# A change to a kernel

A Trainium2 kernel in raw Bass. Each change is traced through the code before it is run; then its result is given, and at the end why.

## The inputs

The reference program's inputs, by name, type and shape:

~~~text
x: float32 [6250, 160]
src: int32 [100000]
dst: int32 [100000]
edge_attr_10: float32 [100000, 10]
edge_attr_12: float32 [100000, 12]
edge_attr_3: float32 [100000, 3]
edge_attr_4: float32 [100000, 4]
edge_attr_64: float32 [100000, 64]
edge_attr_8: float32 [100000, 8]
node_vec1: float32 [6250, 1]
node_vec1_n2: float32 [6250, 1]
node_vec1_n3: float32 [6250, 1]
L0_gnn_W_sc0: float32 [64, 64]
L0_gnn_W_sc1: float32 [32, 32]
L0_gnn_W_l1_0: float32 [64, 64]
L0_gnn_W_l1_1: float32 [32, 32]
L0_gnn_W_fc1: float32 [12, 100]
L0_gnn_W_fc2: float32 [100, 192]
L0_gnn_W_l2_0: float32 [96, 64]
L0_gnn_W_l2_1: float32 [96, 32]
L1_gnn_Ws_sc_a: float32 [64, 64]
L1_gnn_Wv_sc_a: float32 [32, 32]
L1_gnn_Ws_sc_c: float32 [64, 64]
L1_gnn_Wv_sc_c: float32 [32, 32]
L1_gnn_Ws_l1_a: float32 [64, 64]
L1_gnn_Wv_l1_a: float32 [32, 32]
L1_gnn_Ws_l1_c: float32 [64, 64]
L1_gnn_Wv_l1_c: float32 [32, 32]
L1_gnn_W_fc1: float32 [10, 100]
L1_gnn_W_fc2: float32 [100, 192]
L1_gnn_Ws_l2_a: float32 [96, 96]
L1_gnn_Wv_l2_a: float32 [96, 96]
L1_gnn_Ws_l2_c: float32 [96, 96]
L1_gnn_Wv_l2_c: float32 [96, 96]
L1_gnn_Ws_l3: float32 [96, 64]
L1_gnn_Wv_l3: float32 [96, 32]
L2_gnn_W_skip0: float32 [64, 96]
L2_gnn_W_skip1: float32 [32, 32]
L2_gnn_W_nl0: float32 [64, 64]
L2_gnn_W_nl1: float32 [32, 32]
L2_gnn_W_fc1: float32 [64, 64]
L2_gnn_W_fc2: float32 [64, 224]
L2_gnn_W_out_s: float32 [96, 96]
L2_gnn_W_out_v: float32 [128, 32]
L3_gnn_sc_w0: float32 [64, 64]
L3_gnn_sc_w1: float32 [32, 32]
L3_gnn_lin1_w0: float32 [64, 64]
L3_gnn_lin1_w1: float32 [32, 32]
L3_gnn_fc_w1: float32 [8, 64]
L3_gnn_fc_w2: float32 [64, 192]
L3_gnn_lin2_w0: float32 [96, 64]
L3_gnn_lin2_w1: float32 [96, 32]
L3_gnn_lin3_w: float32 [96, 1]
~~~

## The kernel

This version passes the check below. Parts that the changes do not touch are left out, as marked.

~~~python
from contextlib import ExitStack
import numpy as np
import concourse.bass as bass
from concourse import mybir
F32 = mybir.dt.float32
I32 = mybir.dt.int32
BF16 = mybir.dt.bfloat16
U16 = mybir.dt.uint16
ALU = mybir.AluOpType
ACT = mybir.ActivationFunctionType
N = 6250
E = 100000
D = 160
BN = 123
NB = 51
NPAD = BN * NB
LAST = N - (NB - 1) * BN
EC = 782
EPAD = 128 * EC
NOKEY = NPAD - 1
G = 4
GE = 128 * G
NG = 252
ROWS = EPAD + GE
# ... lines 25 to 36 stand in the diff
OUT_SP, OUT_ACT = [(0, 7), (7, 17), (17, 29), (35, 42), (47, NB - 1)], [(29, 35), (42, 47)]
ND, KT = 13, 3
NBK = -(-NB // BLK)
def chunks(c0, n):
    return [(c, min(CHB, c0 + n - c)) for c in range(c0, c0 + n, CHB)]
BCH = [chunks(0, SB0), chunks(SB0 + SLOOP, SB1), chunks(SB0 + 2 * SLOOP + SB1, SB1)]
BL0 = [SB0, SB0 + SLOOP + SB1]
MAGIC = 12582912.0
C_S, C_X = float(np.sin(np.pi / 8)), float(np.cos(np.pi / 8))
R3 = float(np.sqrt(3.0))
LAYERS = [
    dict(t="A", kf=12, c0=0, hid=100, wn=192, vb=96, ch=128, nch=3, scale=float(1 / np.sqrt(12.0)), fn=ACT.Silu),
    dict(t="A", kf=10, c0=12, hid=100, wn=192, vb=96, ch=128, nch=3, scale=1.0, fn=ACT.Silu),
    dict(t="B", kf=64, c0=0, hid=64, wn=224, vb=128, ch=120, nch=4, scale=1.0, fn=ACT.Relu),
    dict(t="A", kf=8, c0=22, hid=64, wn=192, vb=96, ch=128, nch=3, scale=float(1 / np.sqrt(8.0)), fn=ACT.Silu),
]
YC, SRCC, LOCC = 30, 34, 35
SHC, DSTC, LOCB, POSC = 64, 69, 70, 71
_INS = [
    "x", "keya", "keyb", "keyn", "ea", "eb", "e3", "z1", "z2", "z3",
# ... lines 57 to 64 left out
def program(nc, A, out):
    ctx = ExitStack()
    with ctx:
        def sb(name, shape, dt=F32):
            return ctx.enter_context(nc.sbuf_tensor(name, shape, dt))
        def sem(name):
            return ctx.enter_context(nc.semaphore(name))
        TA = nc.dram_tensor("TA", (ROWS, RA), F32).ap()
        TB = nc.dram_tensor("TB", (ROWS, RB), F32).ap()
        PB = nc.dram_tensor("PB", (EPAD, RB - 64), F32).ap()
        HT = nc.dram_tensor("HT", (NPAD, D), F32).ap()
        SC = nc.dram_tensor("SC", (NPAD, 192), F32).ap()
        X = sb("X", [BN, NB, D])
        ACC = sb("ACC", [128, NB * 4 * BN])
        WK = sb("WK", [128, 11736])
        NP = WK[:, 8704:11736]
# ... lines 81 to 83 left out
        ZZ, Z3 = sb("ZZ", [BN, 2, NB]), sb("Z3", [BN, NB])
        Z1, Z2 = ZZ[:, 0, :], ZZ[:, 1, :]
# ... lines 86 to 93 left out
        NI = [sb("NIA", [1, 1], I32), sb("NIB", [1, 1], I32)]
        FLG = sb("FLG", [1, 1], I32)
        WS = [sb("WS0", [64, 128]), sb("WS1", [128, 128]), sb("WS2", [64, 160]), sb("WS3", [64, 128])]
        KV = [sb("KV0", [96, 192]), sb("KV1", [96, 2, 192]), sb("KV2", [96, 192]), sb("KV3", [96, 192])]
        F1 = [sb(f"F1_{l}", [128 if l == 2 else p["kf"], p["hid"]]) for l, p in enumerate(LAYERS)]
        FB = [sb(f"FB{l}", [112 if l == 3 else 6 * p["kf"], p["hid"]], BF16) if l != 2 else None
              for l, p in enumerate(LAYERS)]
        at3 = {0: (24512, 24662), 1: (24762, 24912), 3: (23860, 25012)}
        FP3, FR = {}, {}
        for l, (a3, ar) in at3.items():
            nf, hid = LAYERS[l]["kf"], LAYERS[l]["hid"]
            FP3[l] = [ACC[0:nf, a3 + i * hid // 2:a3 + (i + 1) * hid // 2].bitcast(BF16) for i in range(3)]
            FR[l] = ACC[0:nf, ar:ar + hid]
        identb = sb("identb", [128, 128], BF16)
        F2 = [sb(f"F2_{l}", [128 if l >= 2 else p["hid"], p["wn"]]) for l, p in enumerate(LAYERS)]
        OS = [ACC[0:96, 24000 + o:24000 + o + n] for o, n in ((0, 64), (64, 128), (192, 96), (288, 64))]
        OV = [ACC[0:p, 24352 + o:24352 + o + n] for o, n, p in ((0, 32, 96), (32, 64, 96), (96, 32, 128), (128, 32, 96))]
# ... lines 111 to 115 left out
        ZERO = sb("ZERO", [128, 1])
# ... lines 117 to 119 left out
        keyA, keyB = wk(0, EC).bitcast(I32), wk(EC, EC).bitcast(I32)
        nxt = wk(2 * EC, EC).bitcast(I32)
        rec = wk(3 * EC, EC)
        posA = wk(4 * EC, EC).bitcast(I32)
        sh = wk(5 * EC, 3 * EC).rearrange("p (c k) -> p c k", k=3)
        stage = [wk(8 * EC + i * CHA * RA, CHA * RA) for i in range(2)]
# ... lines 126 to 138 stand in the diff
        at = 0
        def take(n, p=128):
            nonlocal at
            v = WK[0:p, at:at + n]
            at += n
            return v
        r0 = take(8 * G * RB)
# ... lines 146 to 161 left out
        TT = [[r0[:, u * w:(u + 1) * w] for u in range(8)] for w in (G * RA, G * RA, G * RB, G * RA)]
# ... lines 163 to 167 left out
        ga = [ACC[:, NB * 3 * BN + i * G * D:NB * 3 * BN + (i + 1) * G * D] for i in range(2)]
# ... lines 169 to 171 left out
        SL = [tx.rearrange("p t c f -> p (t c f)")[:, u * RB:(u + 2) * RB] for u in range(4)]
# ... lines 173 to 182 left out
        SKE = ACC[0:BN, NB * 3 * BN:NB * 3 * BN + EARLY * D].rearrange("p (j d) -> p j d", j=EARLY)
# ... lines 184 to 188 left out
        RW = [NP[0:96, 1856 + i * 96:1952 + i * 96] for i in range(4)]
        RWT = [NP[0:96, 2368 + i * 96:2464 + i * 96] for i in range(4)]
        RW3s, RW3v = NP[0:96, 2880:2944], NP[0:96, 2944:2976]
# ... lines 192 to 201 left out
        psO = [bank(i) for i in (2, 3, 0, 1)]
        psC = [bank(4), bank(5)]
        nT, nR = [bank(4), bank(5)], [bank(6), bank(7)]
        s_key, s_x, s_w, s_ws, s_sh = (sem(n) for n in ("s_key", "s_x", "s_w", "s_ws", "s_sh"))
        s_g, s_gm = sem("s_g"), sem("s_gm")
        s_d, s_a, s_p = sem("s_d"), sem("s_a"), sem("s_p")
        s_zf = sem("s_zf")
        s_cn, s_cp, s_pos, s_bk = sem("s_cn"), sem("s_cp"), sem("s_pos"), sem("s_bk")
        s_sq, s_sqd, s_shd = sem("s_sq"), sem("s_sqd"), sem("s_shd")
        s_fl, s_gc, s_gi, s_gd, s_gq, s_rk = (sem(n) for n in ("s_fl", "s_gc", "s_gi", "s_gd", "s_gq", "s_rk"))
        s_nx, s_tb, s_free, s_tab = sem("s_nx"), sem("s_tb"), sem("s_free"), sem("s_tab")
# ... lines 213 to 219 stand in the diff
        s_oo, s_xo, s_wz, s_wo, s_ox, s_tl = (sem(n) for n in ("s_oo", "s_xo", "s_wz", "s_wo", "s_ox", "s_tl"))
        s_sk, s_ske, s_skl = [sem(f"s_sk{i}") for i in range(2)], sem("s_ske"), sem("s_skl")
        s_o, s_sg, s_hz = sem("s_o"), sem("s_sg"), sem("s_hz")
        s_an, s_sn = sem("s_an"), sem("s_sn")
        s_az, s_le, s_out = sem("s_az"), sem("s_le"), sem("s_out")
        s_sep, s_xp = sem("s_sep"), sem("s_xp")
        s_rt, s_rc = sem("s_rt"), sem("s_rc")
        class Edge:
            def __init__(self, l):
                self.L = [sem(f"e{l}_L{i}") for i in range(4)]
                self.G = [sem(f"e{l}_G{i}") for i in range(4)]
                self.T, self.E, self.F1, self.S, self.F2, self.M, self.A, self.V, self.D, self.N = (
                    sem(f"e{l}_{n}") for n in ("T", "E", "F1", "S", "F2", "M", "A", "V", "D", "N"))
        EG = [Edge(l) for l in range(4)]
        block = ctx.enter_context(nc.Block())
        NKEYS = 2
        loads = []
        def kron(l, a, col, W):
            t = KV[l][:, a, :] if l == 1 else KV[l][:, :]
            for c in range(3):
                loads.append((t[32 * c:32 * c + 32, col + 32 * c:col + 32 * c + 32], W))
        w = A
        loads += [(WS[0][:, 0:64], w["L0_gnn_W_l1_0"]), (WS[0][:, 64:128], w["L0_gnn_W_sc0"])]
        kron(0, 0, 0, w["L0_gnn_W_l1_1"])
        kron(0, 0, 96, w["L0_gnn_W_sc1"])
        for a, s in enumerate("ac"):
            loads += [(WS[1][64 * a:64 * a + 64, 0:64], w[f"L1_gnn_Ws_l1_{s}"]),
# ... lines 247 to 249 left out
            loads += [(RW[a], w[f"L1_gnn_Ws_l2_{s}"]), (RW[2 + a], w[f"L1_gnn_Wv_l2_{s}"])]
        loads += [(RW3s, w["L1_gnn_Ws_l3"]), (RW3v, w["L1_gnn_Wv_l3"])]
        loads += [(WS[2][:, 0:64], w["L2_gnn_W_nl0"]), (WS[2][:, 64:160], w["L2_gnn_W_skip0"])]
# ... lines 253 to 268 left out
        places = []
        for l, p in enumerate(LAYERS):
            ns = 96 if l == 2 else 64
            for a in range(2 if l == 1 else 1):
# ... lines 273 to 276 left out
                for f0, m, col, nn, src in blocks:
                    for k in range(p["nch"]):
                        x0, x1 = max(f0, k * p["ch"]), min(f0 + m, (k + 1) * p["ch"])
                        if x0 < x1:
                            places.append((WO[l][x0 - k * p["ch"]:x1 - k * p["ch"], k, col:col + nn],
# ... lines 282 to 285 left out
        places.append((WO[3][0:96, 0, 160:161], L3W[:, :]))
        for l in (0, 1, 3):
            nf = LAYERS[l]["kf"]
            for i, k in enumerate((0, 1, 2, 0, 1, 0)):
                places.append((FB[l][nf * i:nf * (i + 1), :], FP3[l][k]))
                if l == 3:
                    places.append((FB[l][64 + nf * i:64 + nf * (i + 1), :], FP3[l][k]))
        def htile(l, j):
            return slice(j * BN, (j + 1) * BN)
# ... lines 295 to 307 left out
                eng.dma_start(SC[htile(ln, j), 0:k], ev[:, 160:160 + k]).then_inc(sm, 16)
        def put(eng, j0, j1):
            eng.wait_ge(s_xo, NB * 3 + j1)
            eng.dma_start(out[j0 * BN:j1 * BN, :].rearrange("(j p) d -> p j d", p=BN), X[:, j0:j1, :]).then_inc(s_out, 16)
        @block.sync
        def _(eng):
# ... lines 314 to 327 stand in the diff
            eng.wait_ge(s_zf, 32)
            k = 0
            v = A["ea"].rearrange("(p c) f -> p (c f)", p=128)
            for c in range(0, EC, CHA):
                if k >= 2:
# ... lines 333 to 341 stand in the diff
                st = t[:, 0:m * RB].rearrange("p (c f) -> p c f", f=RB)
                eng.dma_start(st[:, :, 0:64], ev[:, c:c + m, :] if isinstance(c, int) else ev[:, bass.ds(c, m), :])\
# ... lines 344 to 364 stand in the diff
                n = eng.value_load(NI[b][0:1, 0:1], min_val=NMIN, max_val=NMAX)
                def load(i, u):
                    k = i * 8 if i is n else i * 8 + (u - 3)
                    eng.wait_ge(e.M, 4 if isinstance(i, int) else k)
                    eng.wait_ge(e.N, 4 if isinstance(i, int) else k)
# ... lines 370 to 374 left out
                if l < 2:
                    def slot(i, u):
                        if not isinstance(i, int) or l or u >= 4:
                            eng.wait_ge(s_bs[u % 4], i * 32 + (u // 4 * 16 + 32 * NT0 * l))
                            eng.sem_inc(s_sep, 1)
# ... lines 380 to 387 left out
                    with eng.Fori(1, NT0) as i:
# ... lines 389 to 391 left out
                if l == 3:
                    for u in range(8):
                        load(0, u)
                    eng.wait_ge(s_az, 4)
# ... lines 396 to 411 left out
                eng.sem_inc(s_sep, 1)
                if l < 2:
                    eng.wait_ge(s_le, l + 1)
                    for c, m in BCH[l + 1]:
                        eng.wait_ge(s_free, k - 1)
# ... lines 417 to 433 left out
                if l == 3:
                    eng.sem_inc(s_tl, 1)
# ... lines 436 to 439 left out
            eng.dma_start(out[(NB - 1) * BN:N, :], X[0:LAST, NB - 1, :]).then_inc(s_out, 16)
            eng.wait_ge(s_out, 16 * (len(OUT_SP) + len(OUT_ACT) + 1))
        @block.gpsimd
        def _(eng):
# ... lines 444 to 450 left out
            eng.memset(RSC[96:128, 1:2], float(1 / np.sqrt(2.0))).then_inc(s_g, 1)
# ... lines 452 to 455 left out
            eng.affine_select(out=ident[:, :], in_=ident[:, :], compare_op=ALU.not_equal, fill=1.0, base=0,
                              pattern=[[-1, 128]], channel_multiplier=1).then_inc(s_gm, 1)
            eng.affine_select(out=LT, in_=LT, compare_op=ALU.is_gt, fill=0.0, base=0,
                              pattern=[[1, 128]], channel_multiplier=-1).then_inc(s_gm, 1)
            eng.memset(zero, 0.0).then_inc(s_gm, 1)
            eng.memset(ONE, 1.0).then_inc(s_g, 1)
            for t in WO:
                eng.memset(t[:, :, :], 0.0).then_inc(s_wz, 1)
            eng.memset(ZERO[:, :], 0.0).then_inc(s_wz, 1)
            eng.iota(iota1[:, :], [[1, BN]], base=1, channel_multiplier=0,
                     allow_small_or_imprecise_dtypes=True).then_inc(s_g, 1)
            eng.iota(GI[:, :], [[1, 256]], base=-2, channel_multiplier=0,
                     allow_small_or_imprecise_dtypes=True).then_inc(s_gm, 1)
            k = 0
            def fill(st, sl):
                eng.tensor_copy(st[:, :, SRCC:SRCC + 1].bitcast(I32), keyB[:, sl].unsqueeze(2)).then_inc(s_prep, 1)
                eng.tensor_scalar(st[:, :, LOCC:LOCC + 1], keyA[:, sl].unsqueeze(2), 1.0, None, ALU.add).then_inc(s_prep, 1)
# ... lines 473 to 477 left out
            eng.wait_ge(s_fl, 1)
            flag = eng.value_load(FLG[0:1, 0:1], min_val=0, max_val=EPAD)
            TAv = TA[0:EPAD, :].rearrange("(p c) f -> p (c f)", p=128)
            for case in range(2):
                with eng.If_eq(flag.val, 0) if case == 0 else eng.If_ne(flag.val, 0):
                    if case == 1:
                        eng.wait_ge(s_pos, 1)
                    for k in range(NCHA):
                        eng.wait_ge(s_stg[k % 2], 16 * (k // 2 + 1))
                        st = stage[k % 2][:, 0:CHA * RA].rearrange("p (c f) -> p c f", f=RA)
                        fill(st, slice(k * CHA, (k + 1) * CHA))
# ... lines 489 to 494 left out
                        if k >= 1:
                            eng.wait_ge(s_ra[(k - 1) % 2], 16 * ((k - 1) // 2 + 1) * (1 if case == 0 else CHA))
                            eng.sem_inc(s_free, 1)
                    k = NCHA - 1
                    eng.wait_ge(s_ra[k % 2], 16 * (k // 2 + 1) * (1 if case == 0 else CHA))
                    eng.sem_inc(s_free, 1)
            eng.wait_ge(s_zf, 32)
            eng.sem_inc(s_tab, 1)
# ... lines 503 to 505 left out
            def move(cs, stg):
                nonlocal k
                for n, (c, m) in enumerate(cs):
                    stg_[k % 2] += 32
                    eng.wait_ge(s_stg[k % 2], stg_[k % 2])
                    st = stg[k % 2][:, 0:m * RB].rearrange("p (c f) -> p c f", f=RB)
                    place(TB, lambda q: st[:, q, POSC:POSC + 1].bitcast(I32), st, s_rb[k % 2])
                    cnt[k % 2] += 16 * m
                    if n >= 1:
                        eng.wait_ge(s_rb[(k - 1) % 2], cnt[(k - 1) % 2])
                        eng.sem_inc(s_free, 1)
                    k += 1
                eng.wait_ge(s_rb[(k - 1) % 2], cnt[(k - 1) % 2])
                eng.sem_inc(s_free, 1)
            move(BCH[0], stage)
# ... lines 521 to 531 stand in the diff
                        eng.wait_ge(s_bs[u], 32 * NT0 * 2)
                    eng.sem_inc(s_tab, 1)
                eng.wait_ge(s_bk, NKEYS)
                n = eng.value_load(NI[b][0:1, 0:1], min_val=NMIN, max_val=NMAX)
                eng.wait_ge(s_xn, NB * (l + 1))
                for x in range(NEV):
                    eng.wait_ge(s_hd[x], all_stored(l)[x])
                def follow(i, u):
                    eng.wait_ge(e.A, i * 8 + (u + 1))
                    eng.sem_inc(s_sep, 1)
                def gather(i, u, first=False):
# ... lines 543 to 545 left out
                    eng.sem_inc(s_sep, 1)
                    if first:
                        follow(i, u)
                    for t in range(G):
                        eng.indirect_dma_start(
                            out=GB[l][u % 4][:, t, :], out_offset=None, in_=HT[:, :],
                            in_offset=bass.IndirectOffsetOnAxis(ap=idx[:, t, vc:vc + 1].bitcast(I32), axis=0))\
                           .then_inc(e.G[u % 4], 16)
                def scatter(i, u):
                    st = SL[u % 4][:, 0:RB].rearrange("p (c f) -> p c f", f=RB)
                    eng.wait_ge(s_bl[u % 4], i * 64 + (u // 4 * 32 + 64 * NT0 * l + 32))
                    eng.sem_inc(s_sep, 1)
                    if u % 2 == 0:
                        follow(i, u)
                    place(TB, lambda q: st[:, q, POSC:POSC + 1].bitcast(I32), st, s_bs[u % 4])
                eng.wait_ge(s_az, l + 1)
                if l < 2:
                    with eng.Fori(0, NT0) as i:
# ... lines 564 to 566 left out
                with eng.Fori(NT0 if l < 2 else 0, n) as i:
                    for u in range(8):
                        gather(i, u, u % 2 == 0)
                if l == 2:
                    m = p["nch"] * BN
                    for j in range(NB):
                        eng.wait_ge(s_oo, l * NB + j + 1)
                        x = eng.memset(ACC[:, j * m:(j + 1) * m], 0.0)
                    x.then_inc(s_az, 1)
                if l == 3:
                    eng.wait_ge(s_tl, 1)
                    eng.wait_ge(s_le, 4)
                    eng.dma_start(SKL, SC[EARLY * BN:NPAD, 0:160].rearrange("(j p) d -> p j d", p=BN)).then_inc(s_skl, 16)
        @block.tensor
        def _(eng):
# ... lines 582 to 593 stand in the diff
                eng.matmul(psC[1][:, 1:2], ONE[0:NB, :], GRP, start=True, stop=True).then_inc(s_gi, 1)
                eng.wait_ge(s_gd, b + 1)
                eng.matmul(psC[0][:, 0:256], ONE[0:NB, :], CMP, start=True, stop=True)
                eng.matmul(psC[0][:, 256:512], DDB, CMP, start=True, stop=True).then_inc(s_gq, 1)
            eng.wait_ge(s_w, 16 * len(loads))
            for i in range(4):
# ... lines 600 to 606 left out
            def phase(lo, ln):
# ... lines 608 to 646 left out
                ch, nch = (LAYERS[lo or 0][x] for x in ("ch", "nch"))
# ... lines 648 to 662 left out
                if lo is not None:
                    eng.wait_ge(s_wo, 16 * len(places))
# ... lines 665 to 674 left out
            eng.wait_ge(s_ws, 1)
            eng.wait_ge(s_bk, NKEYS)
            phase(None, 0)
            for l, p in enumerate(LAYERS):
                kf_, hid, wn, ch, nch = (p[x] for x in ("kf", "hid", "wn", "ch", "nch"))
# ... lines 680 to 685 left out
                eng.wait_ge(s_bk, NKEYS)
                n = eng.value_load(NI[b][0:1, 0:1], min_val=NMIN, max_val=NMAX)
                def tfeat(i, u, d):
# ... lines 689 to 699 left out
                    eng.sem_inc(s_sep, 1)
# ... lines 701 to 715 left out
                def edge_f1(i, u, d):
# ... lines 717 to 720 left out
                    eng.sem_inc(s_sep, 1)
# ... lines 722 to 746 left out
                def edge_a(i, u):
# ... lines 748 to 756 left out
                    m.then_inc(e.A, 1)
                eng.wait_ge(s_wo, 16 * len(places))
# ... lines 759 to 769 left out
                eng.wait_ge(s_az, l + 1)
                for q in range(2):
                    eng.matmul(psA[q][0:ch, 0:nch * BN], ACC[0:1, 0:ch], ACC[0:1, 0:nch * BN], start=True, stop=True)\
                       .then_inc(e.A, 1)
# ... lines 774 to 784 left out
                eng.wait_ge(e.F1, n * 8 + 2)
                eng.wait_ge(e.F2, n * 8 + 2)
                eng.wait_ge(e.E, n * 8 + 2)
                eng.wait_ge(e.S, n * 8 + 2)
                eng.wait_ge(s_le, l + 1)
                phase(l, l + 1 if l < 3 else None)
# ... lines 791 to 798 stand in the diff
                def root(k):
                    eng.wait_ge(s_ve, ln * NBK + k + 1)
                    sl = slice(k * BLK, min(NB, (k + 1) * BLK))
                    eng.activation(VE[:, sl], VE[:, sl], ACT.Sqrt).then_inc(s_sd, 1)
                def hid_(j):
                    base = ln * NB
# ... lines 805 to 807 left out
                    elif j >= 4:
                        eng.wait_ge(s_tp, base + j - 3)
                    elif ln:
# ... lines 811 to 813 left out
                    eng.activation(h[j % 4], X[:, j, :], ACT.Relu, bias=NM[:, j:j + 1], scale=RS[:, j:j + 1])\
                       .then_inc(s_h, 1)
                def evac(j):
# ... lines 817 to 823 left out
                    eng.activation(EVL[ln][j % NEV][:, 0:w], nR[j % 2][0:BN, 0:w], ACT.Copy,
                                   scale=Z1[:, j:j + 1] if ln in (0, 3) else 1.0).then_inc(s_ev, 1)
# ... lines 826 to 830 left out
                def clear(j):
                    if j == 0:
                        eng.wait_ge(s_wz, 5)
# ... lines 834 to 839 left out
                    if j == NB - 1:
                        x.then_inc(s_az, 1)
                def spare(j):
                    eng.wait_ge(s_oo, lo * NB + j + 1)
                    eng.activation(OUTB[:, j, :], psO[j % 4][0:BN, 0:161], ACT.Copy).then_inc(s_ox, 1)
                def wave(k):
                    eng.wait_ge(s_an, k + 1)
                    sl = slice(*LASTB[k])
# ... lines 848 to 850 left out
                for t in range(NB + (LAG + 1 if ln is not None else 0)):
                    n = t - LAG
                    if lo == 3:
                        spare(t)
                        for k, (j0, j1) in enumerate(LASTB):
# ... lines 856 to 869 left out
                        if n >= 2 and ln < 3:
                            store(eng, ln, n - 2)
                if ln is not None and ln < 3:
                    store(eng, ln, NB - 1)
                if lo == 3:
# ... lines 875 to 880 stand in the diff
                e, b = EG[l], 0 if p["t"] == "A" else 1
                eng.wait_ge(s_bk, NKEYS)
                n = eng.value_load(NI[b][0:1, 0:1], min_val=NMIN, max_val=NMAX)
                def edge_e(i, u, d):
                    g, q = u + d, (u + d) % 2
# ... lines 886 to 888 left out
                    if l < 2:
                        m = eng.activation(ET[q].bitcast(BF16)[0:6 * kf_, 0:GE], psT[q][0:6 * kf_, :], ACT.Copy)
                    elif l == 2:
                        m = eng.activation(ET[q][:, 0:256], psU[q], ACT.Copy)
                    else:
                        m = eng.activation(ET[q].bitcast(BF16)[:, 0:256], psV[q], ACT.Copy)
# ... lines 895 to 911 left out
                def edge_n(i, u):
                    q = u % 2
                    R, y1 = (RB, SHC) if l == 2 else (RA, YC + 1)
# ... lines 915 to 936 left out
        def _(eng):
            own = 0
            def v(ins):
                nonlocal own
                own += 1
                ins.then_inc(s_d, 1)
                return own
            def w_(k=None):
                eng.wait_ge(s_d, own if k is None else k)
            eng.wait_ge(s_key, 32)
            eng.wait_ge(s_nx, 16)
            v(eng.memset(z16, 0.0))
            def rank(ps, b, sm):
                k = 0
                v_ = 0
                for q in range(NB):
                    t = (cum, kf)[q % 2]
                    eng.tensor_tensor_scan(t, masks[:, q, :], z16, OFF[:, q:q + 1], ALU.add, ALU.add).then_inc(sm, 1)
                    v_ += 1
                    eng.wait_ge(sm, v_)
                    eng.copy_predicated(pos, masks[:, q, :].bitcast(U16), t).then_inc(sm, 1)
# ... lines 958 to 985 stand in the diff
                v(eng.tensor_tensor_scan(INC, psO[1][:, 0:NB], pos[:, 0:NB], 0.0, ALU.add, ALU.add))
                w_()
                v(eng.tensor_tensor(OFF, INC, psO[1][:, 0:NB], ALU.subtract))
# ... lines 989 to 995 stand in the diff
                v(eng.tensor_scalar(NGF, psC[1][0:1, 1:2], 3.5, 0.125, ALU.add, ALU.mult))
                w_()
                v(eng.tensor_scalar(CMP, GI[0:NB, :], ICC, None, ALU.is_ge))
                v(eng.tensor_copy(DDB, DD.to_broadcast([NB, 128])))
# ... lines 1000 to 1046 stand in the diff
            r96 = float(1 / np.sqrt(96.0))
            def mul(t, c):
                v(eng.tensor_scalar(t, t, float(c), None, ALU.mult))
            mul(WS[0][:, 0:64], 1 / 8)
            mul(WS[0][:, 64:128], C_S / 8)
            mul(KV[0][:, 0:96], r32)
# ... lines 1053 to 1058 left out
            v(eng.tensor_scalar(OS[0], OS[0], RSC[0:96, 0:1], float(c), ALU.mult, ALU.mult))
# ... lines 1060 to 1063 left out
            v(eng.tensor_scalar(OS[3], OS[3], RSC[0:96, 0:1], float(c), ALU.mult, ALU.mult))
            mul(OV[3], c)
            v(eng.tensor_scalar(L3W[:, :], L3W[:, :], RSC[0:96, 0:1], float(0.1 * c), ALU.mult, ALU.mult))
            eng.wait_ge(s_rt, 1)
            eng.tensor_copy(NP[0:96, 2368:2752], psN[0][0:96, 0:384]).then_inc(s_rc, 1)
# ... lines 1069 to 1072 left out
            eng.wait_ge(s_x, 64)
            v(eng.tensor_tensor(SA[:, :], Z1, Z3[:, :], ALU.mult))
            v(eng.tensor_tensor(SCC[:, :], Z2, Z3[:, :], ALU.mult))
# ... lines 1076 to 1078 left out
            w_()
# ... lines 1080 to 1088 left out
            eng.sem_inc(s_ws, 1)
            def phase(lo, ln):
                if ln is not None:
                    eng.sem_inc(EG[ln].M, 4)
                    eng.sem_inc(EG[ln].V, 1)
                    eng.sem_inc(EG[ln].A, 2)
# ... lines 1095 to 1131 left out
                def xnode(j):
                    eng.wait_ge(s_ev, ln * NB + j + 1)
                    if ln < 2:
                        eng.tensor_tensor(X[:, j, :], X[:, j, :], EVL[ln][j % NEV][:, 160:320], ALU.add).then_inc(s_xn, 1)
                    else:
                        eng.sem_inc(s_xn, 1)
                def angle(k):
# ... lines 1139 to 1157 left out
                    eng.tensor_scalar(SNC[:, :, sl], SNC[:, :, sl], float(np.float32(np.pi)) * (1 - 1e-7),
                                      -float(np.float32(np.pi)) * (1 - 1e-7), ALU.min, ALU.max).then_inc(s_an, 1)
# ... lines 1160 to 1162 left out
                def fin2(j):
# ... lines 1164 to 1170 left out
                    eng.tensor_tensor(X[:, j, :], X[:, j, :], f, ALU.add).then_inc(s_xo, 1)
                def xout(j):
# ... lines 1173 to 1190 left out
                    else:
# ... lines 1192 to 1202 left out
                        eng.scalar_tensor_tensor(out=X[:, j, :], in0=OUTB[:, j, 0:160], scalar=SNC[:, 0, j:j + 1],
                                                 in1=X[:, j, :], op0=ALU.mult, op1=ALU.add).then_inc(s_xo, 1)
# ... lines 1205 to 1228 left out
            for l, p in enumerate(LAYERS):
# ... lines 1230 to 1235 left out
                eng.wait_ge(s_az, l + 1)
                eng.wait_ge(s_bk, NKEYS)
# ... lines 1238 to 1240 left out
                def parts(u):
                    c0, kf = p["c0"], p["kf"]
# ... lines 1243 to 1250 left out
                if l != 2:
# ... lines 1252 to 1263 left out
                    eng.sem_inc(s_xp, 1)
                def bucket(i, u):
                    return eng.value_load(TI[b][0:1, bass.ds(i * 8 + u, 1)], min_val=0, max_val=NB - 1)
                def add(i, u, q, j):
                    eng.tensor_tensor(acc[:, bass.ds(j, 1), :], acc[:, bass.ds(j, 1), :],
                                      psA[q][0:ch, 0:na].unsqueeze(1), ALU.add).then_inc(e.V, 1)
                eng.wait_ge(e.A, 4)
                with eng.Fori(0, n) as i:
                    for u in range(8):
# ... lines 1273 to 1291 left out
                        eng.wait_ge(e.A, i * 8 + (u + 3))
# ... lines 1293 to 1329 left out
                        else:
# ... lines 1331 to 1360 left out
                            eng.sem_inc(e.M, 1)
# ... lines 1362 to 1364 left out
                eng.wait_ge(e.A, n * 8 + 4)
                eng.tensor_tensor(acc[:, bass.ds(j, 1), :], acc[:, bass.ds(j, 1), :],
                                  psA[0][0:ch, 0:na].unsqueeze(1), ALU.add).then_inc(e.V, 1)
                j = eng.value_load(TI[b][0:1, bass.ds(n * 8 + 1, 1)], min_val=0, max_val=NB - 1)
                eng.wait_ge(e.A, n * 8 + 4)
# ... lines 1370 to 1373 left out
                if l < 2:
                    for u in range(4):
                        eng.wait_ge(s_bs[u], 32 * NT0 * (l + 1))
                eng.tensor_tensor(acc[:, bass.ds(j, 1), :], acc[:, bass.ds(j, 1), :],
                                  psA[1][0:ch, 0:na].unsqueeze(1), ALU.add).then_inc(s_le, 1)
                eng.wait_ge(s_le, l + 1)
                phase(l, l + 1 if l < 3 else None)
def kernel(**inputs):
# ... lines 1382 to 1388 left out
    def key(t):
# ... lines 1390 to 1414 left out
~~~

## The check

Each version is built for the chip and then run in the instruction-level simulator with its race detector on. The run must end, and the outputs must be finite and agree with the reference within bounds. A version can fail by a data race, a semaphore race, a deadlock, NaN or inf, wrong values, a read of memory that it has not written, or a refusal by the build. The simulator fills memory that was never written with NaN and refuses most reads of bytes that still belong to an earlier tile. The race detector takes semaphore waits and drains, with what follows from them, as order. Queue order serves between TensorE's matmuls and transposes, except in the row-tile case below; on another engine it does not order a compute instruction's write after an earlier compute instruction's read, whatever the distance. It also counts as data races, when nothing orders them, two engines on one PSUM bank and 32-partition quadrant, reads included; two matmuls from different row tiles of one tiling mode into one bank and quadrant; and two Pool instructions in which different Q7 cores both read or both write the same 16 partitions, the cores being counted from each operand's start partition. A wait on an engine's compute instruction covers its earlier compute instructions. Most reads of SBUF or PSUM bytes last written under another tensor's name are refused, padding included.

## Change 1, to the kernel above

~~~diff
--- before.py
+++ after.py
@@ -25,12 +25,14 @@
 RA, RB = 36, 72
 CHA, CHB = 34, 16
 NCHA = EC // CHA
-SB0, SB1 = 102, 140
-NT0 = 25
+SB0, SB1 = 198, 140
+NT0 = 19
+HC = EC // 2
 SLOOP = NT0 * 8
-NMIN, NMAX = NT0 + 1, 31
+NMIN, NMAX = 26, 31
 assert SB0 + 2 * SLOOP + 2 * SB1 == EC and EC % CHA == 0
 BLK, LAG = 4, 10
+PL0 = 8
 NEV, SKB = 5, 8
 EARLY = 38
 LASTB = [(0, 7), (7, 17), (17, 29), (29, 42), (42, NB)]
@@ -126,13 +128,17 @@
         PX = ACC[:, 0:EC * (RB - 64)].rearrange("p (c f) -> p c f", f=RB - 64)
         zero = wk(8 * EC, G * RB)
         masks = ACC[:, 0:NB * 391].bitcast(BF16).rearrange("p (b c) -> p b c", c=EC)
-        tb0 = NB * 391
+        half = [ACC[:, i * NB * 196:(i + 1) * NB * 196].bitcast(BF16).rearrange("p (b c) -> p b c", c=392) for i in range(2)]
+        spent = [ACC[:, 6272 + i * 391:6663 + i * 391].bitcast(BF16) for i in range(2)]
+        tb0 = NB * 392
         kf, bq, cum, pos = (ACC[:, tb0 + i * EC:tb0 + (i + 1) * EC] for i in range(4))
         bb = ACC[:, tb0 + 4 * EC:tb0 + 4 * EC + 391].bitcast(BF16)
         z16 = ACC[:, tb0 + 4 * EC + 391:tb0 + 4 * EC + 782].bitcast(BF16)
         LT, ONE = NP[:, 0:128], NP[:, 128:256]
         CNT, INC, OFF = (NP[:, 256 + i * NB:256 + (i + 1) * NB] for i in range(3))
         CF = NP[:, 410:411]
+        CH = [NP[:, 416 + i * NB:416 + (i + 1) * NB] for i in range(2)]
+        OFH = NP[:, 416 + 2 * NB:416 + 3 * NB]
         GI, CMP, BASF = NP[:, 640:896], NP[0:NB, 896:1152], NP[:, 1152:1408]
         GRP, DD, DDB, NGF = NP[0:NB, 411:412], NP[0:NB, 412:413], NP[0:NB, 1408:1536], NP[0:1, 413:414]
         ICC = NP[0:NB, 414:415]
@@ -213,7 +219,7 @@
         s_stg, s_prep = [sem("s_stg0"), sem("s_stg1")], sem("s_prep")
         s_ra, s_rb = [sem("s_ra0"), sem("s_ra1")], [sem("s_rb0"), sem("s_rb1")]
         s_bl, s_bs = ([sem(f"{n}{i}") for i in range(4)] for n in ("s_bl", "s_bs"))
-        s_px = sem("s_px")
+        s_px, s_cf, s_cg, s_mk = [sem("s_px0"), sem("s_px1")], sem("s_cf"), sem("s_cg"), sem("s_mk")
         s_ve, s_sd, s_st = sem("s_ve"), sem("s_sd"), sem("s_st")
         s_h, s_tp, s_ht, s_po, s_ev, s_xn = (sem(n) for n in ("s_h", "s_tp", "s_ht", "s_po", "s_ev", "s_xn"))
         s_hd = [sem(f"s_hd{i}") for i in range(NEV)]
@@ -314,14 +320,6 @@
             eng.dma_start(keyA, A["keya"].rearrange("(p c) -> p c", p=128)).then_inc(s_key, 16)
             eng.dma_start(nxt, A["keyn"].rearrange("(p c) -> p c", p=128)).then_inc(s_nx, 16)
             eng.dma_start(keyB, A["keyb"].rearrange("(p c) -> p c", p=128)).then_inc(s_key, 16)
-            eng.dma_start(X[:, :, :], A["x"].rearrange("(j p) d -> p j d", p=BN)).then_inc(s_x, 16)
-            for t, n in ((Z1, "z1"), (Z2, "z2"), (Z3[:, :], "z3")):
-                eng.dma_start(t, A[n]).then_inc(s_x, 16)
-            eng.wait_ge(s_gm, 2)
-            with nc.allow_non_contiguous_dma(reason="small strided weights"):
-                for d, s in loads:
-                    eng.dma_start(d, s).then_inc(s_w, 16)
-                eng.dma_start(sh, A["e3"].rearrange("(p c) f -> p c f", p=128)).then_inc(s_sh, 16)
             eng.wait_ge(s_gm, 3)
             for T, R in ((TA, RA), (TB, RB)):
                 eng.dma_start(T[EPAD:ROWS, :].rearrange("(p t) f -> p (t f)", p=128), zero[:, 0:G * R]).then_inc(s_zf, 16)
@@ -333,9 +331,7 @@
                     eng.wait_ge(s_free, k - 1)
                 eng.dma_start(stage[k % 2][:, 0:CHA * RA], v[:, c * RA:(c + CHA) * RA]).then_inc(s_stg[k % 2], 16)
                 k += 1
-            eng.wait_ge(s_tb, 1)
-            eng.dma_start(PB.rearrange("(p c) f -> p (c f)", p=128), ACC[:, 0:EC * (RB - 64)]).then_inc(s_px, 16)
-            eng.wait_ge(s_px, 16)
+            eng.wait_ge(s_px[0], 16)
             ev = A["eb"].rearrange("(p c) f -> p c f", p=128)
             pv = PB.rearrange("(p c) f -> p c f", p=128)
             def rows_b(t, c, m, sm):
@@ -344,21 +340,22 @@
                    .then_inc(sm, 16)
                 eng.dma_start(st[:, :, 64:RB], pv[:, c:c + m, :] if isinstance(c, int) else pv[:, bass.ds(c, m), :])\
                    .then_inc(sm, 16)
-            for c, m in BCH[0]:
+            for x, (c, m) in enumerate(BCH[0]):
                 eng.wait_ge(s_free, k - 1)
                 rows_b(stage[k % 2], c, m, s_stg[k % 2])
                 k += 1
-            eng.wait_ge(s_ws, 1)
-            eng.wait_ge(s_wz, 5)
-            for d, o in places:
-                eng.dma_start(d, o).then_inc(s_wo, 16)
+                if x == PL0:
+                    eng.wait_ge(s_ws, 1)
+                    eng.wait_ge(s_wz, 5)
+                if x >= PL0:
+                    for d, o in places[(x - PL0) * 16:(x - PL0 + 1) * 16]:
+                        eng.dma_start(d, o).then_inc(s_wo, 16)
+            eng.wait_ge(s_px[1], 16)
             for l, p in enumerate(LAYERS):
                 e, b = EG[l], 0 if p["t"] == "A" else 1
                 R, T = (RA, TA) if b == 0 else (RB, TB)
                 eng.wait_ge(s_tab, 1 if b == 0 else 2)
-                eng.wait_ge(s_tb, 1)
-                if l == 0:
-                    eng.wait_ge(s_free, k)
+                eng.wait_ge(s_tb, 2)
                 if l:
                     eng.wait_ge(s_le, l)
                 eng.wait_ge(s_bk, NKEYS)
@@ -521,11 +518,7 @@
             for l, p in enumerate(LAYERS):
                 e, b = EG[l], 0 if p["t"] == "A" else 1
                 R, vc = (RA, SRCC) if b == 0 else (RB, DSTC)
-                if l == 0:
-                    eng.wait_ge(s_bk, NKEYS)
-                    eng.wait_ge(s_px, 16)
-                    eng.memset(ACC[:, 0:NB * p["nch"] * BN], 0.0).then_inc(s_az, 1)
-                elif l <= 2:
+                if 1 <= l <= 2:
                     move(BCH[l], stageM)
                 if l == 2:
                     for u in range(4):
@@ -582,12 +575,12 @@
             eng.wait_ge(s_gm, 2)
             eng.wait_ge(s_g, 11)
             eng.wait_ge(s_gm, 4)
+            eng.wait_ge(s_cf, 1)
+            eng.matmul(psO[2][:, 0:1], ONE, CF, start=True, stop=True).then_inc(s_cg, 1)
             for b in range(NKEYS):
                 eng.wait_ge(s_cn, b + 1)
                 eng.matmul(psO[0][:, 0:NB], LT, CNT, start=True, stop=True)
                 eng.matmul(psO[1][:, 0:NB], ONE, CNT, start=True, stop=True)
-                if b == 0:
-                    eng.matmul(psO[1][:, 72:73], ONE, CF, start=True, stop=True)
                 eng.matmul(psO[1][0:NB, 64:65], CNT, ONE[:, 0:1], start=True, stop=True).then_inc(s_cp, 1)
                 eng.wait_ge(s_gc, b + 1)
                 eng.matmul(psC[1][0:NB, 0:1], LT[0:NB, 0:NB], GRP, start=True, stop=True)
@@ -791,8 +784,20 @@
         @block.scalar
         def _(eng):
             own = 0
+            eng.dma_start(sh, A["e3"].rearrange("(p c) f -> p c f", p=128)).then_inc(s_sh, 16)
+            eng.wait_ge(s_gm, 2)
+            with nc.allow_non_contiguous_dma(reason="small strided weights"):
+                for d, o in loads:
+                    eng.dma_start(d, o).then_inc(s_w, 16)
+            eng.dma_start(X[:, :, :], A["x"].rearrange("(j p) d -> p j d", p=BN)).then_inc(s_x, 16)
+            for t, n in ((Z1, "z1"), (Z2, "z2"), (Z3[:, :], "z3")):
+                eng.dma_start(t, A[n]).then_inc(s_x, 16)
             eng.wait_ge(s_sq, 1)
             eng.activation(bq, bq, ACT.Sqrt, scale=1.0 / 3.0).then_inc(s_sqd, 1)
+            pv = PB.rearrange("(p c) f -> p c f", p=128)
+            for x in range(2):
+                eng.wait_ge(s_tb, x + 1)
+                eng.dma_start(pv[:, x * HC:(x + 1) * HC, :], PX[:, x * HC:(x + 1) * HC, :]).then_inc(s_px[x], 16)
             def phase(lo, ln):
                 if ln is not None:
                     eng.sem_inc(EG[ln].N, 4)
@@ -875,6 +880,11 @@
                     for j0, j1 in OUT_ACT:
                         put(eng, j0, j1)
             phase(None, 0)
+            eng.wait_ge(s_px[0], 16)
+            eng.wait_ge(s_px[1], 16)
+            eng.wait_ge(s_wz, 5)
+            m = NB * LAYERS[0]["nch"] * BN
+            eng.activation(ACC[:, 0:m], ZERO[:, :].to_broadcast([128, m]), ACT.Copy).then_inc(s_az, 1)
             for l, p in enumerate(LAYERS):
                 kf_, hid, vb = p["kf"], p["hid"], p["vb"]
                 base = l * NB
@@ -958,28 +968,46 @@
                     v_ += 1
                 eng.wait_ge(sm, v_)
                 eng.tensor_copy(ps, pos).then_inc(s_pos, 1)
-            for b, key in enumerate((keyA, keyB)):
+            v(eng.tensor_scalar(kf, keyA, 1.0, None, ALU.add))
+            w_()
+            eng.scalar_tensor_tensor(out=cum, in0=nxt, scalar=1.0, in1=kf, op0=ALU.add, op1=ALU.is_lt,
+                                     accum_out=CF).then_inc(s_cf, 1)
+            eng.wait_ge(s_cf, 1)
+            for o, (b, key) in enumerate(((1, keyB), (0, keyA))):
                 v(eng.tensor_scalar(kf, key, 1.0, None, ALU.add))
                 w_()
-                if b == 0:
-                    v(eng.scalar_tensor_tensor(out=cum, in0=nxt, scalar=1.0, in1=kf, op0=ALU.add, op1=ALU.is_lt,
-                                               accum_out=CF))
-                v(eng.tensor_scalar(bq, kf, float(-(BN + 1) // 2), 1.0 / BN, ALU.add, ALU.mult))
+                v(eng.tensor_scalar(bq if b else cum, kf, float(-(BN + 1) // 2), 1.0 / BN, ALU.add, ALU.mult))
                 w_()
-                v(eng.tensor_scalar(bq, bq, MAGIC, -MAGIC, ALU.add, ALU.add))
+                v(eng.tensor_scalar(bq if b else cum, bq if b else cum, MAGIC, -MAGIC, ALU.add, ALU.add))
                 w_()
-                v(eng.tensor_copy(bb, bq))
+                v(eng.tensor_copy(bb, bq if b else cum))
                 w_()
-                for q in range(NB):
-                    m = eng.tensor_scalar(masks[:, q, :], bb, float(q), None, ALU.is_equal, ALU.add,
-                                          accum_out=CNT[:, q:q + 1])
-                m.then_inc(s_cn, 1)
+                if b == 1:
+                    eng.wait_ge(s_cg, 1)
+                    eng.tensor_copy(FLG[:, :], psO[2][0:1, 0:1]).then_inc(s_fl, 1)
+                    for q in range(NB):
+                        for x in range(2):
+                            m = v(eng.tensor_scalar(half[x][:, q, 0:HC], bb[:, x * HC:(x + 1) * HC], float(q), None,
+                                                    ALU.is_equal, ALU.add, accum_out=CH[x][:, q:q + 1]))
+                    w_()
+                    eng.tensor_tensor(CNT, CH[0], CH[1], ALU.add).then_inc(s_cn, 1)
+                    eng.wait_ge(s_sh, 16)
+                    v(eng.tensor_tensor(kf, sh[:, :, 0], sh[:, :, 0], ALU.mult))
+                    v(eng.tensor_tensor(cum, sh[:, :, 1], sh[:, :, 1], ALU.mult))
+                    v(eng.tensor_tensor(rec, sh[:, :, 2], sh[:, :, 2], ALU.mult))
+                    w_()
+                    v(eng.tensor_tensor(kf, kf, cum, ALU.add))
+                    w_()
+                    eng.tensor_tensor(bq, kf, rec, ALU.add).then_inc(s_sq, 1)
+                else:
+                    for q in range(NB):
+                        m = eng.tensor_scalar(spent[q % 2], bb, float(q), None, ALU.is_equal, ALU.add,
+                                              accum_out=CNT[:, q:q + 1])
+                    m.then_inc(s_cn, 1)
                 v(eng.memset(pos, 0.0))
-                eng.wait_ge(s_cn, b + 1)
+                eng.wait_ge(s_cn, o + 1)
                 w_()
-                eng.wait_ge(s_cp, b + 1)
-                if b == 0:
-                    eng.tensor_copy(FLG[:, :], psO[1][0:1, 72:73]).then_inc(s_fl, 1)
+                eng.wait_ge(s_cp, o + 1)
                 v(eng.tensor_scalar(GRP, psO[1][0:NB, 64:65], GE / 2 - 0.5, 1.0 / GE, ALU.add, ALU.mult))
                 w_()
                 eng.tensor_scalar(GRP, GRP, MAGIC, -MAGIC, ALU.add, ALU.add).then_inc(s_gc, 1)
@@ -989,7 +1017,7 @@
                 w_()
                 v(eng.scalar_tensor_tensor(out=OFF, in0=OFF, scalar=-1.0, in1=psO[0][:, 0:NB], op0=ALU.add, op1=ALU.add))
                 eng.wait_ge(s_gm, 4)
-                eng.wait_ge(s_gi, b + 1)
+                eng.wait_ge(s_gi, o + 1)
                 v(eng.tensor_tensor(ICC, psC[1][0:NB, 0:1], GRP, ALU.add))
                 v(eng.scalar_tensor_tensor(out=DD, in0=GRP, scalar=-float(GE), in1=psO[1][0:NB, 64:65], op0=ALU.mult,
                                            op1=ALU.add))
@@ -1000,47 +1028,53 @@
                 v(eng.tensor_scalar(NIF[:, :], NGF, MAGIC, -MAGIC, ALU.add, ALU.add))
                 w_()
                 eng.tensor_scalar(NI[b][:, :], NIF[:, :], float(NMIN), None, ALU.max).then_inc(s_gd, 1)
-                eng.wait_ge(s_gd, b + 1)
-                eng.wait_ge(s_gq, b + 1)
+                eng.wait_ge(s_gd, o + 1)
+                eng.wait_ge(s_gq, o + 1)
                 v(eng.scalar_tensor_tensor(out=BASF, in0=GI, scalar=float(GE), in1=psC[0][:, 256:512], op0=ALU.mult,
                                            op1=ALU.add))
                 v(eng.tensor_scalar(BKO[b][:, :], psC[0][:, 0:256], float(NB - 1), float(BN), ALU.min, ALU.mult))
                 v(eng.tensor_scalar(TI[b][0:1, :], psC[0][0:1, 0:256], float(NB - 1), None, ALU.min))
                 w_()
                 eng.tensor_scalar(TI[b][32:33, :], BASF[32:33, :], 0.0, float(EPAD), ALU.max, ALU.min).then_inc(s_bk, 1)
-                eng.wait_ge(s_bk, b + 1)
+                eng.wait_ge(s_bk, o + 1)
                 if b == 0:
                     flag = eng.value_load(FLG[0:1, 0:1], min_val=0, max_val=EPAD)
                     with eng.If_ne(flag.val, 0):
+                        eng.wait_ge(s_px[0], 16)
+                        eng.wait_ge(s_px[1], 16)
+                        for q in range(NB):
+                            m = eng.tensor_scalar(masks[:, q, :], bb, float(q), None, ALU.is_equal, ALU.add,
+                                                  accum_out=CNT[:, q:q + 1])
+                        m.then_inc(s_mk, 1)
+                        eng.wait_ge(s_mk, 1)
                         rank(posA, 0, s_rk)
                         eng.wait_ge(s_pos, 1)
                     pass
                 else:
-                    for q in range(NB):
-                        t = (cum, kf)[q % 2]
-                        v(eng.tensor_tensor_scan(t, masks[:, q, :], z16, OFF[:, q:q + 1], ALU.add, ALU.add))
+                    v(eng.tensor_tensor(OFH, OFF, CH[0], ALU.add))
+                    w_()
+                    for x in range(2):
+                        cs = slice(x * HC, (x + 1) * HC)
+                        for q in range(NB):
+                            t = (cum, kf)[q % 2][:, 0:HC]
+                            v(eng.tensor_tensor_scan(t, half[x][:, q, 0:HC], z16[:, 0:HC], (OFF, OFH)[x][:, q:q + 1],
+                                                     ALU.add, ALU.add))
+                            w_()
+                            v(eng.copy_predicated(pos[:, cs], half[x][:, q, 0:HC].bitcast(U16), t))
                         w_()
-                        v(eng.copy_predicated(pos, masks[:, q, :].bitcast(U16), t))
-                    w_()
-                    v(eng.tensor_copy(PX[:, :, POSC - 64].bitcast(I32), pos))
-                    w_()
-            eng.wait_ge(s_sh, 16)
-            v(eng.tensor_tensor(kf, sh[:, :, 0], sh[:, :, 0], ALU.mult))
-            v(eng.tensor_tensor(cum, sh[:, :, 1], sh[:, :, 1], ALU.mult))
-            v(eng.tensor_tensor(rec, sh[:, :, 2], sh[:, :, 2], ALU.mult))
-            w_()
-            v(eng.tensor_tensor(kf, kf, cum, ALU.add))
-            w_()
-            eng.tensor_tensor(bq, kf, rec, ALU.add).then_inc(s_sq, 1)
-            eng.wait_ge(s_sqd, 1)
-            v(eng.reciprocal(rec, bq))
-            w_()
-            v(eng.tensor_copy(PX[:, :, DSTC - 64].bitcast(I32), keyA))
-            v(eng.tensor_scalar(PX[:, :, LOCB - 64], keyB, 1.0, None, ALU.add))
-            v(eng.tensor_tensor(PX[:, :, 0:3], sh, rec.unsqueeze(2).to_broadcast([128, EC, 3]), ALU.mult))
-            v(eng.tensor_tensor(PX[:, :, 3:5], sh[:, :, 0:2], rec.unsqueeze(2).to_broadcast([128, EC, 2]), ALU.mult))
-            w_()
-            eng.sem_inc(s_tb, 1)
+                        if x == 0:
+                            eng.wait_ge(s_sqd, 1)
+                            v(eng.reciprocal(rec, bq))
+                        v(eng.tensor_copy(PX[:, cs, POSC - 64].bitcast(I32), pos[:, cs]))
+                        v(eng.tensor_copy(PX[:, cs, DSTC - 64].bitcast(I32), keyA[:, cs]))
+                        v(eng.tensor_scalar(PX[:, cs, LOCB - 64], keyB[:, cs], 1.0, None, ALU.add))
+                        w_()
+                        v(eng.tensor_tensor(PX[:, cs, 0:3], sh[:, cs, :],
+                                            rec[:, cs].unsqueeze(2).to_broadcast([128, HC, 3]), ALU.mult))
+                        v(eng.tensor_tensor(PX[:, cs, 3:5], sh[:, cs, 0:2],
+                                            rec[:, cs].unsqueeze(2).to_broadcast([128, HC, 2]), ALU.mult))
+                        w_()
+                        eng.sem_inc(s_tb, 1)
             eng.wait_ge(s_w, 16 * len(loads))
             eng.wait_ge(s_g, 12)
             r32 = float(1 / np.sqrt(32.0))
~~~

### Trace

1. Hunks in order.
- Constants: SB0 198, NT0 19, HC 391, SLOOP 152, NMIN 26, PL0 8.
- ACC views: `half`, `spent`, tb0 = NB*392; NP views CH, OFH.
- Semaphores: s_px becomes a pair; s_cf, s_cg, s_mk are new.
- Sync: the X, Z, weight and `sh` loads leave; the PB store leaves; `places` are spread over BCH[0]; new waits on s_px and s_tb; the wait on s_free at l == 0 is removed.
- GpSimd: the ACC memset at l == 0 is removed.
- TensorE: the CF matmul moves to psO[2], with s_cf and s_cg.
- ScalarE: takes the loads, two PB half stores and the ACC clear.
- VectorE: keyB runs first with half masks; keyA writes its masks into `spent`; full masks only under the flag; PX is written per half.

2. Constants. 198 + 304 + 280 = 782, so the assert holds. BCH[0] has 13 chunks (12 of 16, one of 6). rows_b reads PB columns 0..197, inside half 0 (0..390), and `eng.wait_ge(s_px[0], 16)` covers them. Loop columns start at 198 and cross 391; `eng.wait_ge(s_px[1], 16)` stands before the layer loop. `places` go out for x = 8..12, at most 80 entries. The layer 0, 1, 3 part gives 24 plus 1, and the lines that fix the rest are left out.

3. ACC layout, in fp32 columns. half[0] is 0..9996, half[1] is 9996..19992, tb0 = 19992. kf starts at 19992, bq at 20774, cum at 21556, pos at 22338, bb spans 23120..23511, z16 spans 23511..23902. ACC has 25092 columns, so everything fits. FP3[3] starts at 23860 and now overlaps z16 by 42 columns, where the old z16 ended at 23851. The writer of FP3 sits in left-out lines, after the key stage on VectorE. The last z16 reads are scans followed by a wait. PX spans 0..6256. spent[0] is 6272..6663 and spent[1] is 6663..7054, inside half[0] and clear of PX. CH and OFH span NP 416..569, below GI at 640.

4. Does PX overwrite masks still needed? PX half 0 is columns 0..3128 and PX half 1 is 3128..6256, both inside half[0]. They are written after the x = 0 scans and a `w_()`. The x = 1 scans read half[1], from column 9996 up. The masks survive for as long as they are read.

5. Flag path. `kf` is written, then `w_()`, then the scalar_tensor_tensor reads kf and writes cum and CF with `.then_inc(s_cf, 1)`. `eng.wait_ge(s_cf, 1)` orders the rewrite of kf. TensorE waits s_cf, writes psO[2] (bank 0) and raises s_cg. VectorE waits s_cg before it reads bank 0. In the key stage psO[0], psO[1] and psC use banks 2, 3, 4, 5, so bank 0 has no second user there.

6. keyB masks. For q = 0..50 and x = 0, 1 each instruction writes its own row `half[x][:, q, 0:HC]` and its own column of CH[x]. `bb[:, 391:782]` starts at an odd bf16 element, which is element-aligned and legal. CNT is formed after `w_()`. kf, cum and rec are rewritten after that same `w_()`. bq is rewritten last, and its last reader, the copy to bb, lies before several waits. ScalarE waits s_sq and takes the root, VectorE waits s_sqd before `reciprocal(rec, bq)`. The keyA trip uses cum rather than bq, so the two do not meet.

7. Half scans. q = 0 writes cum, waits, and copy_predicated reads it. q = 1 writes kf, and its `w_()` covers the q = 0 read before q = 2 rewrites cum. Half 1 is seeded with OFH = OFF + CH[0], the per-partition count of half 0, so positions continue correctly. `rec` is written before the `w_()` that precedes its broadcast reads.

8. keyA masks into `spent`. The lines are `m = eng.tensor_scalar(spent[q % 2], bb, ...)` for q = 0..50, with one `m.then_inc(s_cn, 1)` after the loop.
- q = 0 writes 6272..6663, q = 1 writes 6663..7054, q = 2 writes 6272..6663 again.
- Later trips alternate, and q = 50 writes spent[0] for the 26th time.
- No wait, increment or drain lies between q = 0 and q = 2.
- Before the change each trip wrote its own `masks[:, q, :]`, so this overlap is new.
Is a write after a write on one queue ordered? The check grants queue order between TensorE instructions, and names write-after-read as unordered elsewhere; it does not name write-after-write. The Trainium skill, VectorE: DVE Perf Modes, says the drain after each op is a start-to-start gap and not a visibility fence. It also says that one intervening op removed the stale read it measured. The alternation between two buffers puts exactly one op in between. The pair is formally without a semaphore, and whether the detector flags it stays open.

9. Removed `eng.wait_ge(s_free, k)` at l == 0 on sync. That wait held the first `load` until GpSimd had scattered the last BCH[0] chunk out of `stage`.
- `stage` lies at WK 6256..8704, since 8*782 = 6256 and 2*1224 = 2448.
- r0 = take(2304) starts at 0, so TT lies at 0..2304, over keyA, keyB and nxt, not over stage.
- keyA and keyB are read by `fill`, which s_tab covers, and by VectorE before s_tb reaches 2 and s_bk reaches 2.
- `slot` loads into SL, a view of tx taken from WK at an offset in left-out lines. If SL reaches column 6256, sync's writes meet GpSimd's `place` reads of stage with no wait printed.
- TensorE, ScalarE and VectorE edge buffers also come from `take`. Earlier TensorE and VectorE waited s_az, which GpSimd raised only after `move(BCH[0], stage)` had finished.

10. The ACC clear moves to ScalarE. It writes 0..18819 after s_px[0], s_px[1] and s_wz 5, which cover the PB reads and ZERO. It also overwrites `spent` and `masks`; phase(None, 0) follows VectorE's key stage through its statistics waits in left-out lines. The important loss is the one in step 9: s_az no longer implies that BCH[0] is done. The edge loop can start while the stage chunks still stream, now 13 of them rather than 7. Layer 0 loads wait for all of BCH[0] to be issued, but the last two chunks may still be in flight or being scattered. GpSimd's gathers follow its own move. The overlap depends on unseen offsets.

11. Deadlock? VectorE waits s_sh, which is ScalarE's first DMA. ScalarE waits s_sq and s_tb, both raised in the keyB trip. In the flagged case GpSimd waits s_pos; VectorE needs s_px, which ScalarE raises, and TensorE's counts, which need no sync progress. Sync waits s_ws at x = 8, and s_ws needs s_w from ScalarE. There is no cycle. TensorE counts b + 1 match VectorE's o + 1. Each s_px has one DMA.

12. Weighing. Values, counts and space close. Two candidates remain, both races. First met, and present on every schedule, are the repeated VectorE writes into `spent[q % 2]` with no semaphore between them. Second, and only possible, is the early start of layer 0 against `stage` after the s_free wait and the GpSimd s_az went away. The forecast is a data race, with a real chance that the detector accepts same-queue writes and the version passes.

Verdict before the run: it fails with a data race (chance of passing: 42 in 100).

### Result

The version failed with a data race.

~~~text
RaceCondition: Single-core race (core 0)
WRITE(ACC) without proper synchronization with prior op WRITE(ACC) which is DVE instruction #354, but this WRITE is only synchronized with DVE instructions through #353.
Prior Instruction I-16692 : DVE TensorScalarPtr wait:S[s_d]>=346 out=[dt.bfloat16@ACC_set+12544:[[50184, 128], [1, 782]], dt.float32@WK_set+8960:[[11736, 128], [1, 1]]] in=[dt.bfloat16@ACC_set+46240:[[50184, 128], [1, 782]], 0] op0=AluOpType.is_equal reverse0=False op1=AluOpType.add reverse1=False apply_transpose=False is_tensor_scalar_addr=False is_scalar_tensor_tensor=False is_tensor_tensor_scan=False negate_second_output=False 
Current Instruction I-16694 : DVE TensorScalarPtr out=[dt.bfloat16@ACC_set+12544:[[50184, 128], [1, 782]], dt.float32@WK_set+8962:[[11736, 128], [1, 1]]] in=[dt.bfloat16@ACC_set+46240:[[50184, 128], [1, 782]], 2] op0=AluOpType.is_equal reverse0=False op1=AluOpType.add reverse1=False apply_transpose=False is_tensor_scalar_addr=False is_scalar_tensor_tensor=False is_tensor_tensor_scan=False negate_second_output=False 
~~~

## Trying a fix

Step 8 found it. DVE instruction #354 (I-16692, q = 0) and I-16694 (q = 2) both write `ACC_set+12544`, bf16 element 2*6272, which is `spent[0]`; synchronization reaches only #353. Each buffer needs a semaphore wait before it is written again.

~~~diff
--- before.py
+++ after.py
@@ -1002,6 +1002,10 @@
                 else:
                     for q in range(NB):
+                        if q and q % 2 == 0:
+                            w_()
                         m = eng.tensor_scalar(spent[q % 2], bb, float(q), None, ALU.is_equal, ALU.add,
                                               accum_out=CNT[:, q:q + 1])
+                        if q < NB - 1:
+                            v(m)
                     m.then_inc(s_cn, 1)
                 v(eng.memset(pos, 0.0))
~~~

Every mask instruction but the last now raises s_d, and each even q from 2 on first waits for the whole count, which covers both earlier users of the pair of buffers. The last one, q = 50, keeps its single increment of s_cn. No count elsewhere changes, as `own` follows. The main risk is the second candidate of the trace: buffers of layer 0 over `stage` without the removed s_free wait, which this race may have hidden. Chance of passing: 62 in 100.

The patched version passed the check.

The run confirms that #354 and I-16694 needed order; the second candidate, which the forecast feared, drew no message. The patched version was not run on a chip. The patch cures the fault with real semaphore order: 25 full waits, at q = 2, 4, ..., 50. Each of them also waits for q - 1, which wrote the other buffer; the rewrite needs only q - 2.

## Why change 1 failed

The rule comes from the message: a VectorE write must be synchronized with an earlier VectorE write to the same bytes, and one instruction in between does not count. In the passing kernel each trip wrote its own `masks[:, q, :]`, so no two mask writes of one key's loop overlapped.

Only the checker objects: no printed line reads `spent` before it is overwritten, and each trip has its own CNT column. By the printed lines the patch therefore changes no value that is used.

The trace in hindsight. Step 8 decided it. The message settles its open doubt. Step 2 errs in a detail: with BL0 = [198, 490] and SLOOP = 152 the two loop ranges are 198..349 and 490..641, so neither crosses 391; it is BCH[1], 350..489, that does. The wait on `s_px[1]` stands before all of them, so the conclusion holds.

Step 2 (number of `places`), step 3 (the FP3[3] writer) and steps 9 and 10 (offsets of SL, the waits of phase(None, 0)) rested on left-out lines. The second candidate, the removed `eng.wait_ge(s_free, k)` and the ACC clear on ScalarE, stands unchanged in the patched version, which passed, so the check does not flag it. The printed lines do not show why it is safe, since the offsets and waits that decide it are left out.

To carry over. When a change makes VectorE instructions write the same bytes more than once, even as scratch output that nothing reads, check that each rewrite is ordered by a semaphore wait or a drain after the instruction that last wrote them; alternating two buffers is not order for this check.
